# A change to a kernel

A Trainium2 kernel in raw Bass. Each change is traced through the code before it is run; then its result is given, and at the end why.

## The inputs

From the reference program:

~~~python
kernel_name = 'mk_decoder_postln_d1_seqx_r4_c090d8'
~~~

The reference program's inputs, by name, type and shape:

~~~text
x: float32 [4, 512, 512]
ctx_2048: float32 [4, 64, 512]
L0_attn_Wq: float32 [512, 512]
L0_attn_Wk: float32 [512, 512]
L0_attn_Wv: float32 [512, 512]
L0_attn_Wo: float32 [512, 512]
L0_xattn_ln_w: float32 [512]
L0_xattn_ln_b: float32 [512]
L0_xattn_wq: float32 [2048, 512]
L0_xattn_wq_scale: float32 []
L0_xattn_q_in_scale: float32 [512]
L0_xattn_wqx: float32 [2048, 512]
L0_xattn_wqx_scale: float32 []
L0_xattn_qx_in_scale: float32 [512]
L0_xattn_wk: float32 [1024, 512]
L0_xattn_wk_scale: float32 []
L0_xattn_k_in_scale: float32 [512]
L0_xattn_wv: float32 [1024, 512]
L0_xattn_wv_scale: float32 []
L0_xattn_v_in_scale: float32 [512]
L0_xattn_w_kv_x: float32 [2048, 512]
L0_xattn_qln_w: float32 [128]
L0_xattn_qln_b: float32 [128]
L0_xattn_kln_w: float32 [128]
L0_xattn_kln_b: float32 [128]
L0_xattn_qxln_w: float32 [128]
L0_xattn_qxln_b: float32 [128]
L0_xattn_kxln_w: float32 [128]
L0_xattn_kxln_b: float32 [128]
L0_xattn_wproj: float32 [512, 4096]
L0_xattn_proj_w_scale: float32 []
L0_xattn_proj_in_scale: float32 []
L0_xattn_proj_smooth: float32 [4096]
L0_ffn_w_gate_up: float32 [4096, 512]
L0_ffn_w_down: float32 [512, 2048]
~~~

## The kernel

This version passes the check below. Parts that the changes do not touch are left out, as marked.

~~~python
from contextlib import ExitStack
import concourse.bass as bass
from concourse import mybir
F32 = mybir.dt.float32
F16 = mybir.dt.float16
BF16 = mybir.dt.bfloat16
U16 = mybir.dt.uint16
ALU = mybir.AluOpType
ACT = mybir.ActivationFunctionType
AX = mybir.AxisListType
RADD = bass.bass_isa.ReduceOp.add
RMAX = bass.bass_isa.ReduceOp.max
P = 128
NB = 4
S = 512
D = 512
KT = D // P
ST = S // P
NG = 8
SC = 64
F = 2048
FT = F // P
EPS = 1e-5
# ... lines 24 to 27 left out
Q, QX, K, V = range(4)
WPART = ((Q,), (QX,), (K, V))
WCOL = {Q: 0, QX: 256, K: 512, V: 640}
# ... lines 31 to 33 left out
KVPART = ((0,), (1, 2), (3,), ())
# ... lines 35 to 37 left out
    def do(self, ins):
        ins.then_inc(self.sem, 1)
        self.n += 1
    def sync(self):
        self.eng.wait_ge(self.sem, self.base + self.n)
def build(nc, a, out):
    ctx = ExitStack()
    with ctx:
        def sem(name):
            return ctx.enter_context(nc.semaphore(name))
        def sb(stack, name, shape, dt=F32):
            return stack.enter_context(nc.sbuf_tensor(name, shape, dt))
        bank = [ctx.enter_context(nc.psum_tensor(f"bank{i}", [P, 512], F32)) for i in range(8)]
        S0, S1, T0, T1, OB, P0, P1, MB = bank
        SB_, TB_ = [S0, S1], [T0, T1]
        MBh = MB[:, :].bitcast(BF16)
        x1 = sb(ctx, "x1", [P, NB * ST, D])
# ... lines 55 to 70 left out
        pscale = sb(ctx, "pscale", [P, 1])
        smT = sb(ctx, "smT", [P, NG, 4])
        rsT = sb(ctx, "rsT", [P, NG, 4])
        cst = sb(ctx, "cst", [P, 6, 8])
        CPOW = cst[:, 4, 0:7]
# ... lines 76 to 80 left out
        winv = sb(ctx, "winv", [P, 2])
        bnB = sb(ctx, "bnB", [P, 7, 6])
        mvB = sb(ctx, "mvB", [P, 7, 2])
# ... lines 84 to 89 stand in the diff
        rstd = sb(ctx, "rstd", [P, ST])
        yb0 = sb(ctx, "yb0", [P, D], BF16)
        yb = sb(ctx, "yb", [P, 2, D], BF16)
        ymag = sb(ctx, "ymag", [P, D], BF16)
        yck = sb(ctx, "yck", [P, 2, D], BF16)
        ysum = sb(ctx, "ysum", [P, D], BF16)
# ... lines 96 to 98 left out
        Wq, Wk, Wv, Wo = (sb(stA, f"W{c}", [P, KT, D]) for c in "qkvo")
        xT = sb(stA, "xT", [P, 2, KT, S])
        qm = sb(stA, "qm", [P, ST, D])
        kA = sb(stA, "kA", [P, ST, D])
        vT = sb(stA, "vT", [P, KT, S])
        pA = sb(stA, "pA", [P, KT, D])
        xn = sb(stA, "xn", [P, ST, D])
# ... lines 106 to 110 left out
        stB = ExitStack()
        wst = sb(stB, "wst", [P, 2, KT, 256])
        whq = sb(stB, "whq", [P, 2, KT, 512], F16)
        wlq = sb(stB, "wlq", [P, 2, KT, 512], F16)
        whk = sb(stB, "whk", [P, KT, 256], F16)
        wlk = sb(stB, "wlk", [P, KT, 256], F16)
        wpst = sb(stB, "wpst", [P, 4, D])
# ... lines 118 to 124 stand in the diff
        kxr = sb(stB, "kxr", [P, P])
        VB = sb(stB, "VB", [P, 4, 256])
        kxn = sb(stB, "kxn", [P, P])
        qT = sb(stB, "qT", [P, 4, S])
        kT = sb(stB, "kT", [P, S])
        kxT = sb(stB, "kxT", [P, P])
        pr = sb(stB, "pr", [P, 2, S])
        prT = sb(stB, "prT", [P, 2, ST, 2, P])
        px = sb(stB, "px", [P, ST, 2, SC])
        pxT = sb(stB, "pxT", [P, ST, P])
        nmx = sb(stB, "nmx", [P, ST, 2])
        su = sb(stB, "su", [P, ST, 4])
        ri = sb(stB, "ri", [P, 2])
        xmx = sb(stB, "xmx", [P, ST, 2])
        rix = sb(stB, "rix", [P, ST, 2])
        cq = sb(stB, "cq", [P, 2, D], BF16)
        wa = sb(stB, "wa", [P, (W1 + W2)])
        stB.close()
# ... lines 143 to 149 left out
        xib = sb(stC, "xib", [P, D], BF16)
        xiT = sb(stC, "xiT", [P, 2, KT, P], BF16)
        hs = sb(stC, "hs", [P, 2, D])
# ... lines 153 to 156 left out
        yo = sb(stC, "yo", [P, 2, D])
# ... lines 158 to 165 left out
        names = """small_loaded x_loaded w_loadedq w_loadedk w_loadedv w_loadedo ctx_loaded
            wkx_loaded wpst_loaded
            ident_set insc_ready hlq_ready insc_max smax_ready gain_ready
            dve_own pool_own
            qA_made kA_made sA_made vA_made mA_made yA_made xA_turned
            qA_out kA_out pA_exp vA_out mA_out xA_out
# ... lines 172 to 178 stand in the diff
            xi_added xi_made xit_made xit_out gu_made silu_done h_made hr_added hb_ready ht_made ht_out dn_made y_ready
            varX_ready varY_ready rstdX_ready rstdY_ready yo_ready""".split()
# ... lines 181 to 186 left out
        TT = NB * NG
# ... lines 188 to 191 left out
        def split_weights(g, c, k):
            if c in (K, V):
                lo = WCOL[c] - WCOL[K]
                return whk[:, k, lo:lo + P], wlk[:, k, lo:lo + P]
            lo = WCOL[c]
            return whq[:, g % 2, k, lo:lo + 256], wlq[:, g % 2, k, lo:lo + 256]
        def staged(part, c, k):
            lo = WCOL[c] - WCOL[WPART[part % 3][0]]
            return wst[:, part % 2, k, lo:lo + WIDE[c]]
# ... lines 201 to 203 left out
        def _(sp):
            def load_xT(b, slot):
                sp.dma_start(xT[:, slot], a["xT"][b].rearrange("(k p) n -> p k n", p=P)).then_inc(xt_loaded[slot], 16)
# ... lines 207 to 213 left out
            for b in range(NB):
                sp.dma_start(x1[:, b * ST:(b + 1) * ST], a["x"][b].rearrange("(t p) n -> p t n", p=P)).then_inc(s["x_loaded"], 16)
# ... lines 216 to 221 left out
            def load_proj(part):
                if part >= 2:
                    sp.wait_ge(s["wl_ready"], 2 * (part - 1))
                lo = WCOL[WPART[part % 3][0]]
                sp.dma_start(wst[:, part % 2], ktile(a["wcat"][part // 3])[:, :, lo:lo + 256]).then_inc(wst_loaded[part % 2], 16)
            def load_context(g):
                if g:
                    sp.wait_ge(s["kvx_made"], 2 * g)
                sp.dma_start(wkx[:], a["wkvx"][g].rearrange("(k p) n -> p k n", p=P)).then_inc(s["wkx_loaded"], 16)
# ... lines 231 to 234 left out
            def copy_vx(u):
                even, odd = (2 * u) % 4, (2 * u + 1) % 4
                sp.wait_ge(s["kvx_out"], u + 1)
# ... lines 238 to 268 left out
            sp.wait_ge(s["proj_q_made"], 4 * TT)
            sp.wait_ge(s["proj_kv_made"], 3 * TT)
# ... lines 271 to 292 left out
        def _(pe):
            mm = nc.tensor.matmul
# ... lines 295 to 306 left out
            def stage_a(b, slot, first):
                pe.wait_ge(xt_loaded[slot], 16 * (b // 2) + 16)
                if first:
                    pe.wait_ge(s["w_loadedq"], 16)
                for i in range(ST):
                    if not first:
                        pe.wait_ge(s["yA_added"], ST * b + (i + 1 - ST))
                    product(bank[i][:], lambda k: xT[:, slot, k, i * P:(i + 1) * P], lambda k: Wq[:, k, :]).then_inc(s["qA_made"], 1)
# ... lines 315 to 318 left out
                for i in range(ST):
                    pe.wait_ge(s["qA_out"], ST * b + i + 1)
                    product(bank[i][:], lambda k: xT[:, slot, k, i * P:(i + 1) * P], lambda k: Wk[:, k, :]).then_inc(s["kA_made"], 1)
# ... lines 322 to 328 left out
                for f in range(KT):
                    product(bank[f][:], lambda k: Wv[:, k, f * P:(f + 1) * P], lambda k: xT[:, slot, k, :]).then_inc(s["vA_made"], 1)
# ... lines 331 to 343 left out
            def project(dst, c, n, j):
                b = n % NB
                for k in range(KT):
                    for m, w in enumerate(split_weights(n // NB, c, k)):
                        ins = mm(dst, XQ[:, c, k, b * S + j * P:b * S + (j + 1) * P], w,
# ... lines 349 to 354 stand in the diff
                    ins = project(P0[:, 256 * i:256 * i + 256], c, n, j)
                ins.then_inc(s["proj_q_made"], 1)
            def proj_kv(n, part):
                if 3 * n + part:
                    pe.wait_ge(s["kv_out"], 3 * n + part)
                if n % NB == 0 and part == 0:
                    pe.wait_ge(s["wl_ready"], 6 * (n // NB) + 6)
                if part == 0:
                    pe.wait_ge(s["kvx_out"], n // 2 + 1)
                    if n >= 2:
                        pe.wait_ge(s["kxt_out"], (n - 1) // 2 + 1)
                for i, j in enumerate(KVPART[part]):
                    for c, lo in ((K, 0), (V, P)):
                        ins = project(P1[:, 256 * i + lo:256 * i + lo + P], c, n, j)
                ins.then_inc(s["proj_kv_made"], 1)
            def kvx(u):
                for k in range(KT):
                    ins = mm(P1[:, 0:256], cT[:, k, (u % 2) * P:(u % 2 + 1) * P], wkx[:, k, :], start=(k == 0), stop=(k == KT - 1))
                ins.then_inc(s["kvx_made"], 1)
            def turn_q(n, j):
                pe.wait_ge(s["nq_ready"], 4 * n + j + 1)
                for h in range(4):
# ... lines 377 to 389 stand in the diff
                n, st = T // ST, T % ST
# ... lines 391 to 396 stand in the diff
                if st == 0:
                    pe.wait_ge(s["pxt_out"], n + 1)
                    pe.wait_ge(s["vx_copied"], 32 * (n // 2) + 32)
                for h in range(2):
                    ins = mm(OB[:, (2 + h) * P:(3 + h) * P], VB[:, n % 4, h * P:(h + 1) * P], pxT[:, st, :], start=True, stop=True)
# ... lines 402 to 409 stand in the diff
            pe.wait_ge(s["xq_ready"], KT * (NB - 1))
            pe.wait_ge(s["ctx_loaded"], 16)
# ... lines 412 to 419 stand in the diff
                if j:
                    if j > 1:
                        pe.wait_ge(s["qt_out"], j - 1)
                    turn_q(0, j - 1)
            pe.wait_ge(s["qt_out"], 3)
            turn_k(0)
            turn_kx(0)
            def pair(g, b, first, last):
                n = 4 * g + b
                nxt = not (last and b == 3)
                for st in range(ST):
                    T = 4 * n + st
                    if st == 0:
                        pe.wait_ge(s["kt_out"], n + 1)
                    for h in range(2):
                        if T:
                            pe.wait_ge(s["exp_done"], 2 * T + (h - 1))
                        if h == 0:
                            pe.wait_ge(s["qt_out"], 4 * n + st + 1)
                        mm(SB_[h][:], qT[:, h, st * P:(st + 1) * P], kT[:, :], start=True, stop=True).then_inc(s["scores_made"], 1)
                    if st == 1:
                        pe.wait_ge(s["px_scaled"], n + 1)
                        pe.wait_ge(s["pt_out"], 2 * T - 1)
# ... lines 443 to 468 stand in the diff
                            pe.wait_ge(s["pxt_out"], n + 1)
                        elif T:
                            pe.wait_ge(s["pt_out"], 2 * T + (h - 1))
# ... lines 472 to 474 left out
                        if h == 0 and st == 0:
                            pe.wait_ge(s["qt_out"], 4 * n + 3)
                            turn_q(n, 3)
                        if h == 0 and st in (1, 2) and nxt:
                            if st == 1:
                                pe.wait_ge(s["xs_sub"], n + 1)
                            else:
                                pe.wait_ge(s["qt_out"], 4 * n + 4 + 1)
# ... lines 483 to 507 stand in the diff
                            for h in range(2):
                                ins = mm(MB[:, (t * 2 + h) * SC:(t * 2 + h + 1) * SC], qT[:, 2 + h, t * P:(t + 1) * P],
                                         kxT[:, (b % 2) * SC:(b % 2 + 1) * SC], start=True, stop=True)
                        ins.then_inc(s["xs_made"], 1)
# ... lines 512 to 520 stand in the diff
            for g in range(1, NG - 1):
                for b in range(NB):
                    pair(g, b, False, False)
            for b in range(NB):
# ... lines 525 to 531 stand in the diff
            def turn_x(t, par):
                pe.wait_ge(s["xi_made"], t + 1)
                if par or not (isinstance(t, int) and t == 0):
# ... lines 535 to 538 left out
            def gate_up(t, par, first):
                pe.wait_ge(s["xit_out"], t + 1)
                for j in range(4):
                    for half in range(2):
# ... lines 543 to 548 left out
                        col = half * F + j * D
                        for k in range(KT):
                            ins = mm(dst[:], xiT[:, par, k, :], wgu[:, k, col:col + D], start=(k == 0), stop=(k == KT - 1))
# ... lines 552 to 571 left out
            pe.wait_ge(s["acc_done"], LT)
# ... lines 573 to 588 left out
        def _(act):
            act_f = nc.scalar.activation
            def copy(dst, src):
                return act_f(dst, src, ACT.Copy)
            def x_out(b):
                for k in range(KT):
# ... lines 595 to 597 left out
                    act_f(xL[:, k, :], bank[4 + k][:], ACT.Identity, bias=lnc[:, 1, k:k + 1], scale=lnc[:, 0, k:k + 1]).then_inc(s["xA_out"], 1)
            act.wait_ge(s["small_loaded"], 16 * 5)
            for b in range(NB):
                for i in range(ST):
                    act.wait_ge(s["qA_made"], ST * b + i + 1)
                    copy(qm[:, i, :], bank[i][:]).then_inc(s["qA_out"], 1)
                if b:
                    x_out(b - 1)
                for i in range(ST):
                    act.wait_ge(s["kA_made"], ST * b + i + 1)
                    copy(kA[:, i, :], bank[i][:]).then_inc(s["kA_out"], 1)
                for e in range(KT):
                    act.wait_ge(s["maxA_ready"], KT * b + e + 1)
                    act_f(pA[:, e, :], bank[4 + e][:], ACT.Exp, bias=mxA[:, e:e + 1], scale=0.25, accum_out=suA[:, e:e + 1]).then_inc(s["pA_exp"], 1)
                for f in range(KT):
                    act.wait_ge(s["vA_made"], KT * b + f + 1)
                    copy(vT[:, f, :], bank[f][:]).then_inc(s["vA_out"], 1)
                for f in range(KT):
                    act.wait_ge(s["mA_made"], KT * b + f + 1)
                    copy(qm[:, f, :], bank[4 + f][:]).then_inc(s["mA_out"], 1)
            x_out(NB - 1)
            def split_high(part, ks):
                act.wait_ge(wst_loaded[part % 2], 16 * (part // 2) + 16)
                for c in WPART[part % 3]:
                    for k in ks:
                        ins = act_f(split_weights(part // 3, c, k)[0], staged(part, c, k), ACT.Copy, scale=srel[:, c, k:k + 1])
                ins.then_inc(s["wh_ready"], 1)
            def rows_proj(g):
                act.wait_ge(s["wpst_loaded"], 16 * g + 16)
# ... lines 627 to 643 stand in the diff
                for half in range(2):
                    lo = half * SC
                    ins = copy(VB[lo:lo + SC, (2 * u + half) % 4, half * P:(half + 1) * P], P1[lo:lo + SC, P:2 * P])
                ins.then_inc(s["kvx_out"], 1)
            def qt_out(n, j):
                act.wait_ge(s["qt_made"], 4 * n + j + 1)
                for c in range(2):
                    ins = act_f(qT[:, 2 * c:2 * c + 2, j * P:(j + 1) * P], MB[:, c * 256:(c + 1) * 256].rearrange("p (h s) -> p h s", h=2),
                                ACT.Identity, scale=hlq[:, 2 * c:2 * c + 1], bias=hlq[:, 2 * c + 1:2 * c + 2])
                ins.then_inc(s["qt_out"], 1)
            def kt_out(n):
                act.wait_ge(s["kt_made"], n + 1)
                act_f(kT[:, :], MB[:, :], ACT.Identity, scale=hln[:, 2:3], bias=hln[:, 3:4]).then_inc(s["kt_out"], 1)
            def kxt_out(u):
                act.wait_ge(s["kxt_made"], u + 1)
                act_f(kxT[:, :], P1[:, 256:256 + P], ACT.Identity, scale=hln[:, 6:7], bias=hln[:, 7:8]).then_inc(s["kxt_out"], 1)
# ... lines 660 to 662 left out
            for part in range(3):
                split_high(part, (0, 1))
                split_high(part, (2, 3))
# ... lines 666 to 672 stand in the diff
            kxt_out(0)
            act.wait_ge(s["gain_ready"], 1)
            rows_proj(0)
            def sum_abs(g, b, n, first):
# ... lines 677 to 679 left out
                act_f(wa[:, 0:W1], wa[:, 0:W1], ACT.Abs, accum_out=asum[:, b, 0:1])
                act_f(wa[:, W1:W1 + W2], wa[:, W1:W1 + W2], ACT.Abs, accum_out=asum[:, b, 1:2]).then_inc(s["abs_made"], 1)
            def ob_out(T):
# ... lines 683 to 685 left out
                for c in range(4):
                    ins = act_f(yb[:, T % 2, c * P:(c + 1) * P], OB[:, c * P:(c + 1) * P], ACT.Copy, scale=rsT[:, T // 16, c:c + 1])
                ins.then_inc(s["ob_out"], 1)
            def pair(g, b, first, last):
                n = 4 * g + b
                nxt = not (last and b == 3)
                for st in range(ST):
                    T = 4 * n + st
                    for h in range(2):
                        act.wait_ge(s["max_ready"], 2 * T + h + 1)
                        if T:
                            act.wait_ge(s["pt_made"], 2 * T + (h - 1))
                        act_f(pr[:, h, :], SB_[h][:], ACT.Exp, bias=nmx[:, st, h:h + 1], accum_out=su[:, st, h:h + 1]).then_inc(s["exp_done"], 1)
# ... lines 699 to 712 stand in the diff
                            act.wait_ge(s["av_made"], T - 1)
                        copy(prT[:, st % 2, :, h, :], TB_[h][:].rearrange("p (t s) -> p t s", t=ST)).then_inc(s["pt_out"], 1)
                        if h == 0 and st == 0:
                            qt_out(n, 3)
                        if h == 0 and st in (1, 2) and nxt:
                            qt_out(n + 1, st - 1)
                        if h == 1 and st == 3 and nxt:
                            qt_out(n + 1, 2)
                    if st == 2:
                        if nxt and b % 2:
                            kxt_out((n + 1) // 2)
# ... lines 724 to 729 left out
                    if st == 0:
                        if nxt and b % 2:
                            kvx_out((n + 1) // 2)
# ... lines 733 to 739 stand in the diff
                for b in range(NB):
                    pair(g, b, False, False)
            for b in range(NB):
                pair(NG - 1, b, False, True)
            LT = 4 * TT
            ob_out(LT - 1)
            NT = NB * ST
            def xt_out(t, par):
                act.wait_ge(s["xit_made"], t + 1)
                copy(xiT[:, par, :, :], MBh[:, 0:512].rearrange("p (c s) -> p c s", c=4)).then_inc(s["xit_out"], 1)
            def xi_out(t, par):
                act.wait_ge(s["xi_added"], t + 1)
                if par or not (isinstance(t, int) and t == 0):
                    act.wait_ge(s["xit_made"], t)
                act_f(xib[:], xi[:], ACT.Copy, bias=-INT_ROUND).then_inc(s["xi_made"], 1)
            def silu(t, par, j, first=False):
# ... lines 756 to 758 left out
                act_f(hs[:, j % 2, :], bank[(2 * j) % 4][:], ACT.Silu, scale=am2[:, par, 0:1]).then_inc(s["silu_done"], 1)
            def hb_out(t, j, first):
# ... lines 761 to 763 left out
                act_f(hb[:, j * D:(j + 1) * D], hi_[:, j * D:(j + 1) * D], ACT.Copy, bias=-INT_ROUND).then_inc(s["hb_ready"], 1)
            def h_out(t, first):
                for u in range(2):
# ... lines 767 to 769 left out
                    copy(hT[:, 8 * u:8 * u + 8, :], bank[4 + u][:, :].bitcast(BF16).rearrange("p (c s) -> p c s", c=8)).then_inc(s["ht_out"], 1)
            for c in range(12):
                act.wait_ge(s["tern_scaled"], c + 1)
                act_f(tern(c), wch[:, c % NCH, :], ACT.Copy, bias=-INT_ROUND).then_inc(s["tern_int"], 1)
# ... lines 774 to 799 left out
        def _(dve):
# ... lines 801 to 840 left out
            v.tensor_scalar(geps[:], gain[:], EPS, None, ALU.mult).then_inc(s["hlq_ready"], 1)
            v.tensor_scalar(rsT[:, :, 0:2], rsT[:, :, 0:2], vgain[:, 0:1], None, ALU.mult).then_inc(s["gain_ready"], 1)
# ... lines 843 to 864 left out
            for b in range(NB):
# ... lines 866 to 868 left out
                for e in range(KT):
# ... lines 870 to 872 left out
                    v.tensor_scalar(mxA[:, e:e + 1], riA[:, e:e + 1], -0.25, None, ALU.mult).then_inc(s["maxA_ready"], 1)
                for e in range(KT):
# ... lines 875 to 877 left out
                    v.tensor_scalar(pA[:, e, :], pA[:, e, :], riA[:, e:e + 1], None, ALU.mult).then_inc(s["pA_scaled"], 1)
# ... lines 879 to 881 left out
                for i in range(ST):
                    dve.wait_ge(s["yA_made"], ST * b + i + 1)
                    v.tensor_tensor(x1[:, b * ST + i, :], bank[i][:], x1[:, b * ST + i, :], ALU.add).then_inc(s["yA_added"], 1)
                dve.wait_ge(s["yA_added"], ST * b + ST)
                ln_rows(lambda t: x1[:, b * ST + t, :], lambda t: x1[:, b * ST + t, :], None, False, 2 * b + 1)
                own.sync()
                ln_rows(lambda t: x1[:, b * ST + t, :], lambda t: xn[:, t, :], s["xn_ready"], True, 2 * b + 2)
            def split_low(part, half):
                dve.wait_ge(s["wh_ready"], 2 * part + half + 1)
                for c in WPART[part % 3]:
                    for k in (2 * half, 2 * half + 1):
                        wh, wl = split_weights(part // 3, c, k)
                        ins = v.scalar_tensor_tensor(out=wl, in0=staged(part, c, k), scalar=srel[:, c, k:k + 1],
# ... lines 895 to 903 stand in the diff
                        dve.wait_ge(s["kv_out"], 3 * n + j + 1)
                    v.bn_stats(bnB[:, 4 + i, :], KV[:, par, t, 0:P])
                    slots.append(4 + i)
                if j == 0 and n % 2 == 0:
                    dve.wait_ge(s["kvx_out"], n // 2 + 1)
                    v.bn_stats(bnB[:, 6, :], kxr[:, :])
                    slots.append(6)
                own.do(v.memset(pad[:], 0.0))
                own.sync()
# ... lines 913 to 928 stand in the diff
                    own.do(v.reciprocal(ri[:, h:h + 1], su[:, st, h:h + 1]))
                    own.sync()
                    v.tensor_scalar(pr[:, h, :], pr[:, h, :], ri[:, h:h + 1], None, ALU.mult).then_inc(s["pr_scaled"], 1)
            def round_terms(T):
                par = T % 2
                dve.wait_ge(s["ob_out"], T + 1)
                own.do(v.tensor_scalar(yb[:, par], yb[:, par], FP8_MAX, -FP8_MAX, ALU.min, ALU.max))
                own.sync()
                own.do(v.tensor_scalar(ymag[:].bitcast(U16), yb[:, par].bitcast(U16), 0x7F80, None, ALU.bitwise_and))
                own.sync()
                own.do(v.tensor_scalar(yck[:, par], ymag[:], FP8_TINY, FP8_ROUND, ALU.max, ALU.mult))
                own.sync()
                own.do(v.tensor_tensor(ysum[:], yb[:, par], yck[:, par], ALU.add))
                own.sync()
                if T >= 2:
                    dve.wait_ge(s["out_made"], T - 1)
                v.tensor_tensor(cq[:, par, :], ysum[:], yck[:, par], ALU.subtract).then_inc(s["cq_ready"], 1)
            def accumulate(T, slot):
                dve.wait_ge(s["out_made"], T + 1)
                v.scalar_tensor_tensor(out=x1[:, slot, :], in0=P0[:, :], scalar=pscale[:, 0:1], in1=x1[:, slot, :],
                                       op0=ALU.mult, op1=ALU.add).then_inc(s["acc_done"], 1)
            dve.wait_ge(s["yA_made"], ST * NB)
            dve.wait_ge(s["wh_ready"], 1)
            own.do(v.memset(mvB[:], 0.0))
            own.sync()
            for part in range(3):
                split_low(part, 0)
                split_low(part, 1)
            for j in range(4):
# ... lines 958 to 990 stand in the diff
                        xs = MB[:, :].rearrange("p (t h s) -> p t h s", h=2, t=ST)
                        own.do(v.tensor_reduce(xmx[:, :, :], xs, AX.X, ALU.max))
                        own.sync()
                        v.tensor_tensor(px[:].rearrange("p t h s -> p (t h) s"), MB[:, :].rearrange("p (u s) -> p u s", s=SC),
                                        xmx[:].rearrange("p t h -> p (t h)").unsqueeze(2).to_broadcast([P, 2 * ST, SC]),
                                        ALU.subtract).then_inc(s["xs_sub"], 1)
                        dve.wait_ge(s["xexp_done"], n + 1)
                        own.do(v.tensor_reduce(su[:, :, 2:4], px[:, :, :, :], AX.X, ALU.add))
                        own.sync()
                        own.do(v.reciprocal(rix[:], su[:, :, 2:4]))
                        own.sync()
                        v.tensor_tensor(px[:].rearrange("p t h s -> p (t h) s"), px[:].rearrange("p t h s -> p (t h) s"),
                                        rix[:].rearrange("p t h -> p (t h)").unsqueeze(2).to_broadcast([P, 2 * ST, SC]),
                                        ALU.mult).then_inc(s["px_scaled"], 1)
                        if nxt:
                            head_stats(n + 1, 0, (b + 1) % 2)
            for b in range(NB):
                pair(0, b, True, False)
            for g in range(1, NG - 1):
                for b in range(NB):
                    pair(g, b, False, False)
            for b in range(NB):
                pair(NG - 1, b, False, True)
            LT = 4 * TT
            dve.wait_ge(s["abs_added"], NG)
            v.tensor_reduce(asum2[:], asum1[:].rearrange("p b w -> p w b"), AX.X, ALU.add).then_inc(s["abs_ready"], 1)
            accumulate(LT - 3, 13)
            round_terms(LT - 1)
            accumulate(LT - 2, 14)
            dve.wait_ge(s["absum_ready"], 1)
            own.do(v.tensor_scalar(wsc[:, 0:1], asum3[:, 0:1], 1.0 / (2 * F * D), EPS, ALU.mult, ALU.max))
            own.do(v.tensor_scalar(wsc[:, 1:2], asum3[:, 1:2], 1.0 / (F * D), EPS, ALU.mult, ALU.max))
            own.sync()
            own.do(v.reciprocal(winv[:], wsc[:]))
            own.sync()
            accumulate(LT - 1, 15)
            dve.wait_ge(s["acc_done"], LT)
            NT = NB * ST
            def stats(src, slot, done):
                own.do(v.bn_stats(bnC[:, slot, :], src))
                own.sync()
                v.memset(padC[:], 0.0)
                v.bn_aggr(mvC[:, slot, :], bnC[:, slot, :]).then_inc(done, 1)
            def scales(par, w, wait=None):
                own.do(v.tensor_scalar(am[:, w, 1:2], am[:, w, 0:1], EPS, 1.0 / 127.0, ALU.max, ALU.mult))
                own.sync()
                own.do(v.reciprocal(am2[:, par, 2 + w:3 + w], am[:, w, 1:2]))
                own.do(v.tensor_scalar(am2[:, par, w:w + 1], am[:, w, 1:2], wsc[:, w:w + 1], None, ALU.mult))
                own.sync()
            def x_stats(t):
                stats(x1[:, t, :], 0, s["varX_ready"])
            def x_prepare(t, par):
# ... lines 1043 to 1051 left out
                v.tensor_scalar(xi[:], x1[:, t, :], am2[:, par, 2:3], INT_ROUND, ALU.mult, ALU.add).then_inc(s["xi_added"], 1)
            def h_make(t, par, j):
                dve.wait_ge(s["gu_made"], 8 * t + 2 * j + 2)
                dve.wait_ge(s["silu_done"], 4 * t + j + 1)
                v.scalar_tensor_tensor(out=hh[:, par, j * D:(j + 1) * D], in0=bank[(2 * j + 1) % 4][:], scalar=am2[:, par, 0:1],
                                       in1=hs[:, j % 2, :], op0=ALU.mult, op1=ALU.mult).then_inc(s["h_made"], 1)
# ... lines 1058 to 1062 left out
            def h_round(t, par, j, first):
                if not first:
                    dve.wait_ge(s["hb_ready"], 4 * t + (j - 3))
                v.tensor_scalar(hi_[:, j * D:(j + 1) * D], hh[:, par, j * D:(j + 1) * D], am2[:, par, 3:4], INT_ROUND,
                                ALU.mult, ALU.add).then_inc(s["hr_added"], 1)
            def y_make(t, par):
                dve.wait_ge(s["dn_made"], t + 1)
                v.scalar_tensor_tensor(out=y[:], in0=bank[6][:], scalar=am2[:, par, 1:2], in1=x1[:, t, :],
                                       op0=ALU.mult, op1=ALU.add).then_inc(s["y_ready"], 1)
                dve.wait_ge(s["y_ready"], t + 1)
                stats(y[:], 1, s["varY_ready"])
            def y_out(t, par, stores):
# ... lines 1075 to 1077 left out
                v.tensor_scalar(yo[:, par], y[:], mvC[:, 1, 0:1], rsC[:, 1:2], ALU.subtract, ALU.mult).then_inc(s["yo_ready"], 1)
            def tern_scale(c):
                w = 0 if c < 8 else 1
                dve.wait_ge(chunk_loaded[c % NCH], 16 * (c // NCH + 1))
                v.tensor_scalar(wch[:, c % NCH, :], wch[:, c % NCH, :], winv[:, w:w + 1], INT_ROUND, ALU.mult, ALU.add).then_inc(s["tern_scaled"], 1)
# ... lines 1083 to 1100 left out
            def two_tiles(turn, first, last):
                for par in range(2):
# ... lines 1103 to 1116 left out
                    if not f:
                        stores = turn + (par - 1)
                        y_out(t - 1, 1 - par, None if isinstance(turn, int) and stores == 0 else stores)
                    if not last and not (isinstance(t, int) and t + 3 >= NT):
# ... lines 1121 to 1131 left out
        def _(pool):
            g = nc.gpsimd
            own = Chain(pool, s["pool_own"])
            for m in (identf, identb):
                own.do(g.memset(m[:], 0.0))
            own.sync()
# ... lines 1138 to 1144 stand in the diff
            pool.wait_ge(s["insc_max"], 1)
            g.partition_all_reduce(smax[:], smaxp[:], P, RMAX).then_inc(s["smax_ready"], 1)
            for i in range(2 * NB):
                pool.wait_ge(s["varA_ready"], i + 1)
                own.do(g.tensor_tensor(vE[:], mv[:, :, 1], cst[:, 2, 0:ST], ALU.add))
                own.sync()
                g.tensor_tensor(rstd[:], vE[:], cst[:, 4, 0:ST], ALU.pow).then_inc(s["rstdA_ready"], 1)
# ... lines 1152 to 1159 stand in the diff
                for st in range(ST):
                    T = 4 * n + st
                    if nxt:
# ... lines 1163 to 1179 left out
            def deviation(slot, var, count, done):
# ... lines 1181 to 1183 left out
                g.tensor_tensor(rsC[:, slot:slot + 1], vC[:, slot:slot + 1], cst[:, 4, 0:1], ALU.pow).then_inc(done, 1)
# ... lines 1185 to 1236 left out
~~~

## The check

Each version is built for the chip and then run in the instruction-level simulator with its race detector on. The run must end, and the outputs must be finite and agree with the reference within bounds. A version can fail by a data race, a semaphore race, a deadlock, NaN or inf, wrong values, a read of memory that it has not written, or a refusal by the build. The simulator fills memory that was never written with NaN and refuses most reads of bytes that still belong to an earlier tile. The race detector takes semaphore waits and drains, with what follows from them, as order. Queue order serves between TensorE's matmuls and transposes, except in the row-tile case below; on another engine it does not order a compute instruction's write after an earlier compute instruction's read, whatever the distance. It also counts as data races, when nothing orders them, two engines on one PSUM bank and 32-partition quadrant, reads included; two matmuls from different row tiles of one tiling mode into one bank and quadrant; and two Pool instructions in which different Q7 cores both read or both write the same 16 partitions, the cores being counted from each operand's start partition. A wait on an engine's compute instruction covers its earlier compute instructions. Most reads of SBUF or PSUM bytes last written under another tensor's name are refused, padding included.

## Change 1, to the kernel above

~~~diff
--- before.py
+++ after.py
@@ -84,6 +84,8 @@
         pad = sb(ctx, "pad", [P, 1])
         gvar = sb(ctx, "gvar", [P, 7])
         rdev = sb(ctx, "rdev", [P, 7])
+        nbias = sb(ctx, "nbias", [P, 4])
+        nmean = sb(ctx, "nmean", [P, 4])
         mv = sb(ctx, "mv", [P, ST, 2])
         bnA = sb(ctx, "bnA", [P, ST, 6])
         vE = sb(ctx, "vE", [P, ST])
@@ -118,7 +120,6 @@
         wp = sb(stB, "wp", [P, 4, D], BF16)
         wkx = sb(stB, "wkx", [P, KT, 256])
         cT = sb(stB, "cT", [P, KT, NB * SC])
-        raw = sb(stB, "raw", [P, D])
         nq = sb(stB, "nq", [P, 2, D])
         KV = sb(stB, "KV", [P, 2, ST, 256])
         kn = sb(stB, "kn", [P, ST, P])
@@ -172,7 +173,7 @@
             maxA_ready pA_scaled yA_added varA_ready rstdA_ready xn_ready xq_ready
             scores_made proj_q_made proj_kv_made kvx_made av_made pt_made qt_made kt_made kxt_made
             xs_made pxt_made out_made
-            max_ready exp_done raw_out kv_out kvx_out qt_out kt_out kxt_out ob_out pt_out pxt_out xexp_done
+            max_ready exp_done kn_ready kv_out kvx_out qt_out kt_out kxt_out ob_out pt_out pxt_out xexp_done
             bn_ready stats_ready nq_ready pr_scaled xs_sub px_scaled cq_ready acc_done
             wh_ready wl_ready wp_ready vx_cleared vx_copied
             abs_loaded abs_made abs_added abs_ready absum_ready tern_scaled tern_int tern_made
@@ -349,6 +350,8 @@
                                  start=(k == 0 and m == 0), stop=(k == KT - 1 and m == 1))
                 return ins
             def proj_q(n, j):
+                if 4 * n + j:
+                    pe.wait_ge(s["nq_ready"], 4 * n + j)
                 for i, c in enumerate((Q, QX)):
                     if n % NB == 0 and j == 0:
                         pe.wait_ge(s["wl_ready"], 6 * (n // NB) + 2 * (i + 1))
@@ -377,13 +380,13 @@
                     ins = nc.tensor.transpose(MB[:, h * P:(h + 1) * P], nq[:, j % 2, h * P:(h + 1) * P], identf[:])
                 ins.then_inc(s["qt_made"], 1)
             def turn_k(n):
-                pe.wait_ge(s["nq_ready"], 4 * n + 3)
+                pe.wait_ge(s["kn_ready"], 3 * n + 3)
                 for t in range(ST):
                     ins = nc.tensor.transpose(MB[:, t * P:(t + 1) * P], kn[:, t, :], identf[:])
                 ins.then_inc(s["kt_made"], 1)
             def turn_kx(n):
                 pe.wait_ge(s["ident_set"], 2)
-                pe.wait_ge(s["nq_ready"], 4 * n + 1)
+                pe.wait_ge(s["kn_ready"], 3 * n + 1)
                 pe.wait_ge(s["kv_out"], 3 * n + 3)
                 nc.tensor.transpose(P1[:, 256:256 + P], kxn[:, :], identf[:]).then_inc(s["kxt_made"], 1)
             def av(T):
@@ -391,6 +394,8 @@
                 pe.wait_ge(s["pt_out"], 2 * T + 2)
                 if T:
                     pe.wait_ge(s["ob_out"], T)
+                if T >= 2:
+                    pe.wait_ge(s["acc_done"], T - 1)
                 for t in range(ST):
                     mm(OB[:, 0:2 * P], KV[:, n % 2, t, P:2 * P], prT[:, st % 2, t, :, :].rearrange("p h s -> p (h s)"),
                        start=(t == 0), stop=(t == ST - 1))
@@ -402,8 +407,9 @@
                 ins.then_inc(s["av_made"], 1)
             def project_out(T):
                 pe.wait_ge(s["cq_ready"], T + 1)
+                pe.wait_ge(s["ob_out"], min(T + 2, 4 * TT))
                 for c in range(4):
-                    ins = mm(P0[:, :], cq[:, T % 2, c * P:(c + 1) * P], wp[:, c, :], start=(c == 0), stop=(c == 3))
+                    ins = mm(OB[:, :], cq[:, T % 2, c * P:(c + 1) * P], wp[:, c, :], start=(c == 0), stop=(c == 3))
                 ins.then_inc(s["out_made"], 1)
             pe.wait_ge(s["xA_out"], KT * NB)
             pe.wait_ge(s["yA_added"], ST * NB)
@@ -412,8 +418,6 @@
             pe.wait_ge(s["wkx_loaded"], 16)
             kvx(0)
             for j in range(4):
-                if j:
-                    pe.wait_ge(s["raw_out"], j)
                 if j < 3:
                     proj_kv(0, j)
                 proj_q(0, j)
@@ -443,26 +447,22 @@
                         for t in range(ST):
                             ins = nc.tensor.transpose(T0[:, t * P:(t + 1) * P], px[:, t, :, :].rearrange("p h c -> p (h c)"), identf[:])
                         ins.then_inc(s["pxt_made"], 1)
-                    def next_proj():
-                        if T >= 3:
-                            pe.wait_ge(s["acc_done"], T - 2)
-                        if st < 3:
-                            proj_kv(n + 1, st)
-                        pe.wait_ge(s["raw_out"], 4 * n + 4 + st)
-                        proj_q(n + 1, st)
-                    if nxt and st in (1, 3):
-                        next_proj()
+                    if nxt and st in (1, 2):
+                        proj_kv(n + 1, st)
                     if T:
                         av(T - 1)
-                    if nxt and st == 2:
-                        next_proj()
+                    if nxt and st:
+                        proj_q(n + 1, st)
+                    if nxt and st == 0 and b % 2 == 0:
+                        proj_kv(n + 1, 0)
+                    if nxt and st == 0 and b % 2:
+                        pe.wait_ge(s["kv_out"], 3 * n + 3)
+                        if b == 3:
+                            pe.wait_ge(s["wkx_loaded"], 16 * g + 32)
+                        kvx((n + 1) // 2)
                     if nxt and st == 3:
                         pe.wait_ge(s["qt_out"], 4 * n + 4 + 2)
                         turn_k(n + 1)
-                    if st == 0 and T >= 2:
-                        pe.wait_ge(s["acc_done"], T - 2)
-                        pe.wait_ge(s["raw_out"], 4 * n + 4)
-                        project_out(T - 2)
                     for h in range(2):
                         pe.wait_ge(s["pr_scaled"], 2 * T + h + 1)
                         if st == 1 and h == 0:
@@ -483,25 +483,14 @@
                             turn_q(n + 1, st - 1)
                     if st == 2 and nxt and b % 2:
                         turn_kx(n + 1)
-                    if st and T >= 2:
+                    if T >= 2:
                         if b == 0 and st == 2:
                             pe.wait_ge(s["wp_ready"], g + 1)
-                        if T >= 3:
-                            pe.wait_ge(s["acc_done"], T - 2)
-                        pe.wait_ge(s["raw_out"], 4 * n + 4 + (st + 1 if nxt else 0))
                         project_out(T - 2)
                     if st == 3 and nxt:
                         pe.wait_ge(s["kt_out"], n + 2)
                         turn_q(n + 1, 2)
                     if st == 0:
-                        if nxt:
-                            if b % 2:
-                                pe.wait_ge(s["kv_out"], 3 * n + 3)
-                                if b == 3:
-                                    pe.wait_ge(s["wkx_loaded"], 16 * g + 32)
-                                kvx((n + 1) // 2)
-                            else:
-                                proj_kv(n + 1, 0)
                         pe.wait_ge(s["qt_out"], 4 * n + 4)
                         pe.wait_ge(s["kxt_out"], n // 2 + 1)
                         for t in range(ST):
@@ -512,9 +501,6 @@
                         if nxt:
                             if b % 2:
                                 proj_kv(n + 1, 0)
-                            if T >= 2:
-                                pe.wait_ge(s["acc_done"], T - 1)
-                            pe.wait_ge(s["raw_out"], 4 * n + 4)
                             proj_q(n + 1, 0)
             for b in range(NB):
                 pair(0, b, True, False)
@@ -525,7 +511,6 @@
                 pair(NG - 1, b, False, True)
             LT = 4 * TT
             av(LT - 1)
-            pe.wait_ge(s["acc_done"], LT - 2)
             project_out(LT - 2)
             pe.wait_ge(s["acc_done"], LT - 1)
             project_out(LT - 1)
@@ -627,17 +612,16 @@
                 for c in range(4):
                     ins = copy(wp[:, c, :], wpst[:, c, :])
                 ins.then_inc(s["wp_ready"], 1)
-            def raw_kv(n, j, par):
-                act.wait_ge(s["proj_q_made"], 4 * n + j + 1)
-                if not (isinstance(n, int) and 4 * n + j == 0):
-                    act.wait_ge(s["nq_ready"], 4 * n + j)
-                copy(raw[:, :], P0[:, :]).then_inc(s["raw_out"], 1)
-                kv_copy(n, j, par)
-            def kv_copy(n, part, par):
-                if KVPART[part]:
-                    act.wait_ge(s["proj_kv_made"], 3 * n + part + 1)
-                    lo, hi = KVPART[part][0], KVPART[part][-1] + 1
-                    copy(KV[:, par, lo:hi, :].rearrange("p t c -> p (t c)"), P1[:, 0:256 * (hi - lo)]).then_inc(s["kv_out"], 1)
+            def q_norm(n, j):
+                act.wait_ge(s["stats_ready"], 4 * n + j + 1)
+                for h in range(4):
+                    ins = act_f(nq[:, j % 2, h * P:(h + 1) * P], P0[:, h * P:(h + 1) * P], ACT.Identity,
+                                scale=rdev[:, h:h + 1], bias=nbias[:, h:h + 1])
+                ins.then_inc(s["nq_ready"], 1)
+            def kv_copy(n, part):
+                act.wait_ge(s["proj_kv_made"], 3 * n + part + 1)
+                lo, hi = KVPART[part][0], KVPART[part][-1] + 1
+                copy(KV[:, n % 2, lo:hi, :].rearrange("p t c -> p (t c)"), P1[:, 0:256 * (hi - lo)]).then_inc(s["kv_out"], 1)
             def kvx_out(u):
                 act.wait_ge(s["kvx_made"], u + 1)
                 copy(kxr[:, :], P1[:, 0:P])
@@ -666,7 +650,9 @@
             act.wait_ge(s["vx_cleared"], 1)
             kvx_out(0)
             for j in range(4):
-                raw_kv(0, j, 0)
+                if j < 3:
+                    kv_copy(0, j)
+                    q_norm(0, j)
                 if j:
                     qt_out(0, j - 1)
             kt_out(0)
@@ -699,14 +685,16 @@
                     if st == 1:
                         act.wait_ge(s["pxt_made"], n + 1)
                         copy(pxT[:, :, :].rearrange("p t s -> p (t s)"), T0[:, :]).then_inc(s["pxt_out"], 1)
-                    if nxt and st in (1, 3):
-                        raw_kv(n + 1, st, (b + 1) % 2)
+                    if st == 0:
+                        q_norm(n, 3)
+                    elif nxt:
+                        q_norm(n + 1, st - 1)
+                    if nxt and st in (1, 2):
+                        kv_copy(n + 1, st)
                     if T:
                         ob_out(T - 1)
                     if nxt and st == 3:
                         kt_out(n + 1)
-                    if nxt and st == 2:
-                        raw_kv(n + 1, st, (b + 1) % 2)
                     for h in range(2):
                         act.wait_ge(s["pt_made"], 2 * T + h + 1)
                         if h == 0 and T >= 2:
@@ -733,7 +721,7 @@
                         act.wait_ge(s["xs_sub"], n + 1)
                         act_f(px[:, :, :, :], px[:, :, :, :], ACT.Exp).then_inc(s["xexp_done"], 1)
                         if nxt:
-                            raw_kv(n + 1, 0, (b + 1) % 2)
+                            kv_copy(n + 1, 0)
             for b in range(NB):
                 pair(0, b, True, False)
             for g in range(1, NG - 1):
@@ -895,9 +883,9 @@
                                                      in1=wh, op0=ALU.mult, op1=ALU.subtract)
                 ins.then_inc(s["wl_ready"], 1)
             def head_stats(n, j, par):
-                dve.wait_ge(s["raw_out"], 4 * n + j + 1)
+                dve.wait_ge(s["proj_q_made"], 4 * n + j + 1)
                 for h in range(4):
-                    v.bn_stats(bnB[:, h, :], raw[:, h * P:(h + 1) * P])
+                    v.bn_stats(bnB[:, h, :], P0[:, h * P:(h + 1) * P])
                 slots = list(range(4))
                 for i, t in enumerate(KVPART[j]):
                     if i == 0:
@@ -913,16 +901,13 @@
                 for h in slots:
                     ins = v.bn_aggr(mvB[:, h, :], bnB[:, h, :])
                 ins.then_inc(s["bn_ready"], 1)
-            def head_norm(n, j, par):
+            def k_norm(n, j, par):
                 dve.wait_ge(s["stats_ready"], 4 * n + j + 1)
                 if j == 0 and n % 2 == 0:
                     v.tensor_scalar(kxn[:, :], kxr[:, :], mvB[:, 6, 0:1], rdev[:, 6:7], ALU.subtract, ALU.mult)
                 for i, t in enumerate(KVPART[j]):
-                    v.tensor_scalar(kn[:, t, :], KV[:, par, t, 0:P], mvB[:, 4 + i, 0:1], rdev[:, 4 + i:5 + i], ALU.subtract, ALU.mult)
-                for h in range(4):
-                    ins = v.tensor_scalar(nq[:, j % 2, h * P:(h + 1) * P], raw[:, h * P:(h + 1) * P], mvB[:, h, 0:1], rdev[:, h:h + 1],
-                                          ALU.subtract, ALU.mult)
-                ins.then_inc(s["nq_ready"], 1)
+                    ins = v.tensor_scalar(kn[:, t, :], KV[:, par, t, 0:P], mvB[:, 4 + i, 0:1], rdev[:, 4 + i:5 + i], ALU.subtract, ALU.mult)
+                ins.then_inc(s["kn_ready"], 1)
             def scale_rows(T, st):
                 for h in range(2):
                     dve.wait_ge(s["exp_done"], 2 * T + h + 1)
@@ -958,33 +943,27 @@
                 quant_x(NB - 1, j)
                 head_stats(0, j, 0)
                 if j < 3:
-                    head_norm(0, j, 0)
+                    k_norm(0, j, 0)
             def pair(g, b, first, last):
                 n = 4 * g + b
                 nxt = not (last and b == 3)
                 for st in range(ST):
                     T = 4 * n + st
-                    if T >= 3 and st != 1:
+                    if T >= 3:
                         accumulate(T - 3, (4 * b + st - 3) % 16)
                     for h in range(2):
                         dve.wait_ge(s["scores_made"], 2 * T + h + 1)
                         v.tensor_reduce(nmx[:, st, h:h + 1], SB_[h][:], AX.X, ALU.max, negate=True).then_inc(s["max_ready"], 1)
-                    if st == 0:
-                        head_norm(n, 3, b % 2)
-                    elif nxt:
-                        head_norm(n + 1, st - 1, (b + 1) % 2)
+                    if nxt and st:
+                        k_norm(n + 1, st - 1, (b + 1) % 2)
                     scale_rows(T, st)
-                    if nxt and st in (1, 3):
-                        head_stats(n + 1, st, (b + 1) % 2)
                     if T:
                         round_terms(T - 1)
-                    if nxt and st == 2:
+                    if nxt and st:
                         head_stats(n + 1, st, (b + 1) % 2)
                     if b < 3 and not last and st == 3:
                         split_low(3 * (g + 1) + b, 0)
                     if st == 0:
-                        if T >= 2:
-                            accumulate(T - 2, (4 * b - 2) % 16)
                         if b and not last:
                             split_low(3 * (g + 1) + b - 1, 1)
                         dve.wait_ge(s["xs_made"], n + 1)
@@ -1138,7 +1117,7 @@
             for m in (identf, identb):
                 g.affine_select(out=m[:], in_=m[:], compare_op=ALU.not_equal, fill=1.0, base=0, pattern=[[-1, P]],
                                 channel_multiplier=1).then_inc(s["ident_set"], 1)
-            for i, c in enumerate((32.0, 1.0 / P, EPS, 0.5, -0.5)):
+            for i, c in enumerate((32.0, 1.0 / P, EPS, 0.5, -0.5, -1.0)):
                 own.do(g.memset(cst[:, i, :], c))
             own.do(g.memset(asum1[:], 0.0))
             own.sync()
@@ -1152,8 +1131,13 @@
             def deviations(tile):
                 pool.wait_ge(s["bn_ready"], tile + 1)
                 own.do(g.tensor_tensor(gvar[:], mvB[:, :, 1], geps[:], ALU.add))
-                own.sync()
-                g.tensor_tensor(rdev[:], gvar[:], CPOW, ALU.pow).then_inc(s["stats_ready"], 1)
+                own.do(g.tensor_tensor(nmean[:], mvB[:, 0:4, 0], cst[:, 5, 0:4], ALU.mult))
+                own.sync()
+                if tile:
+                    pool.wait_ge(s["nq_ready"], tile)
+                own.do(g.tensor_tensor(rdev[:], gvar[:], CPOW, ALU.pow))
+                own.sync()
+                g.tensor_tensor(nbias[:], nmean[:], rdev[:, 0:4], ALU.mult).then_inc(s["stats_ready"], 1)
             def pair(gr, b, first, last):
                 n = 4 * gr + b
                 nxt = not (last and b == 3)
~~~

### Trace

1. The diff, hunk by hunk.
   - Two SBUF tensors `nbias`, `nmean` [P,4] come in.
   - `raw` [P,D] goes.
   - Semaphore `raw_out` goes and `kn_ready` comes.
   - `proj_q` waits `nq_ready`.
   - `turn_k` and `turn_kx` wait `kn_ready`.
   - `av` waits `acc_done`.
   - `project_out` writes bank OB instead of P0 and waits `ob_out`.
   - PE's `pair` is reordered: `proj_kv`, `kvx`, `proj_q`, `project_out`. The old `acc_done` and `raw_out` waits go.
   - ACT: `q_norm` reads P0 and writes `nq`; `kv_copy` stands alone.
   - DVE: `head_stats` reads P0, `k_norm` handles keys only, and `accumulate` is called once per step from T=3.
   - Pool: `cst[:,5]` is set to -1, and `deviations` makes `nmean`, `rdev`, `nbias`.

2. Space and operands. `raw` frees 2048 bytes per partition and the two small tensors take 32 bytes. `cst` is [P,6,8], so index 5 exists. Its memset is followed by `own.sync()`. ACT reads PSUM with [P,1] scale and bias from SBUF, and DVE `bn_stats` reads one PSUM input. Pool touches only SBUF. The Trainium skill allows all of these accesses.

3. P0 between PE, DVE and ACT in the query path. Can `proj_q(n,j)` overwrite P0 too early?
   - It waits `nq_ready` >= 4n+j, the previous tile's `q_norm`.
   - `q_norm` waits `stats_ready` 4n+j+1, which follows `bn_ready`, which follows the DVE reads.
   - So PE write, DVE read and ACT read are serial. For tile 5 that is `proj_q_made` 6, `bn_ready` 6, `stats_ready` 6, `nq_ready` 6, and then tile 6 writes. Closed.

4. Pool buffers.
   - `rdev` and `nbias` for tile t follow `pool.wait_ge(s["nq_ready"], tile)`, so ACT's reads are done.
   - DVE's `k_norm` reads of `rdev[:,4:7]` precede the next `head_stats`, and its `bn_ready` covers them.
   - `nmean` for tile t+1 is rewritten after `bn_ready` t+2. That needs `proj_q_made` t+2, hence `nq_ready` t+1, hence `stats_ready` t+1, which the old read of `nmean` increments.
   - `mvB` is safe even at j=3, where `k_norm` is absent: `head_stats(1,0)` needs `proj_q_made` 5, `nq_ready` 4, `stats_ready` 4. Closed.

5. `nq` and `kn`.
   - `q_norm(n+1,0)` rewrites slot 0 after ACT has run `qt_out(n,2)`, which waited for that transpose.
   - `q_norm(0,2)` in the prologue follows `qt_out(0,0)`. `q_norm(n,3)` follows `qt_out(n,1)`.
   - `kn_ready` rises three times per n, so `turn_k` at 3n+3 and `turn_kx` at 3n+1 count correctly.

6. P1. Early `kvx` at odd b waits `kv_out` 3n+3. Early `proj_kv(n+1,0)` at even b waits `kv_out` 3(n+1) and also `kxt_out`. At n=1 (b=1) `kvx(1)` waits 6, and ACT's `kvx_out(1)` precedes `kv_copy(2,0)`. At n=2, `proj_kv(3,0)` waits `kxt_out` (3-1)//2+1 = 2, so the read of P1[256:384] is over. Closed.

7. Does the order deadlock?
   - Prologue: `proj_q(0,1)` waits `nq_ready` 1. ACT gives it after `kv_copy(0,0)`, `stats_ready` 1 and the DVE statistics. `proj_q(0,3)` waits 3, given by the `j < 3` loop. `deviations(3)` waits 3 as well.
   - Middle step T=6 (n=1, st=2): PE does scores, `proj_kv(2,2)`, `av(5)` (needs `acc_done` 4), then `proj_q(2,2)` (needs `nq_ready` 10).
   - DVE begins the step with `accumulate(3)`, giving `acc_done` 4. It needs `out_made` 4 from PE step 5.
   - ACT gives `q_norm(2,1)`, `nq_ready` 10, after its exps. It needs `stats_ready` 10, from `head_stats(2,1)` in DVE step 5.
   - `project_out(4)` waits `ob_out` 6, given after `av(5)`.
   - Tail: `project_out(LT-2)` waits `ob_out` LT, and `project_out(LT-1)` waits `acc_done` LT-1. No cycle shows.

8. OB. `av(T)` writes after `ob_out` T and `acc_done` T-1. `project_out(T-2)` at step T writes after `ob_out` T, so ACT's read of `av(T-1)` is over. The full OB bank now holds the output projection of tile T-2. Who reads it?

9. The reader is `accumulate`, which no hunk alters:
   `v.scalar_tensor_tensor(out=x1[:, slot, :], in0=P0[:, :], scalar=pscale[:, 0:1], in1=x1[:, slot, :],`
   `project_out` now has `ins = mm(OB[:, :], cq[...], wp[...])`. The reader waits `out_made` for a write to OB and then reads P0. The only printed writer of P0 in the attention loop is `project(P0[:, 256 * i:256 * i + 256], c, n, j)`. The projection in OB is never added to `x1`; the next `av` overwrites it.

10. Is that stray P0 read also a race or bank conflict? First trip, DVE step T=3, `accumulate(0)`:
   - It waits `out_made` 1, from `project_out(0)` in PE step 2. That comes after `proj_q(1,2)` on the same queue, so the write to P0 is finished.
   - The next writer `proj_q(1,3)` follows `av(2)`, which waits `acc_done` 1, that is this read.
   - ACT's earlier `q_norm(1,1)` was waited for by `proj_q(1,2)`. The next, `q_norm(1,2)`, follows the exp that waits `max_ready` 7, and DVE issues that maximum after `accumulate(0)`; the wait covers it.

11. The awkward trip is st=1, T=5, `accumulate(2)`. `project_out(2)` in PE step 4 comes before `proj_q(2,0)`, so could that matmul collide? DVE's previous step ended with `head_stats(2,0)`, which waited `proj_q_made` 9, so the write is complete. `proj_q(2,1)` comes after `av(4)`, which waits `acc_done` 3. `q_norm(2,0)` comes after an exp waiting `max_ready` 11, issued after `accumulate(2)`. Ordered too.
   At st=0, T=4, `accumulate(1)` follows `out_made` 2, which comes after `proj_q(1,3)`. `q_norm(1,3)` comes after exps of step 4. Ordered. In the last pair no `proj_q` follows and only `q_norm(n,3)` reads P0, at st 0 after the exps.

12. What values result? At T=3 P0 holds the raw projection of query tile (1,2), columns Q and QX. `x1[:,0]` gains `pscale` times that instead of attention output times `wp`. The same happens for all 128 tiles. P0 was written under its own name and is finite, so this is no NaN and no unwritten read. Slots `(4*b + st - 3) % 16` are right, so only the addend is wrong. The later normalisation cannot recover the missing attention term.

13. Weighing. Printed waits keep the queues alive and order every examined P0 and OB access. The certain fault on every schedule is the unmoved reader: `project_out` fills OB while `accumulate` adds P0. A race on P0 is the lesser possibility and steps 10 and 11 close it. The forecast is finite outputs that disagree with the reference.

Verdict before the run: it gives wrong values (chance of passing: 3 in 100).

### Result

The version failed with a data race.

~~~text
PsumBankConflict: PSUM bank conflict (core 0): PE WRITE(bank6) and the earlier Activation READ(bank6) both use PSUM bank 6, partitions 0-31, and nothing orders them: the earlier instruction is Activation instruction #138 and engine PE is only synchronized with Activation instructions through #137.
Prior Instruction I-12733 : ACT Activation wait:S[kxt_made]>=1 out=[dt.float32@kxT_set:[[128, 128], [1, 128]]] in=[dt.float32@bank6_set+256:[[512, 128], [1, 128]], dt.float32@hln_set+7:[[8, 128], [1, 1]], dt.float32@hln_set+6:[[8, 128], [1, 1]], 0] func=ActivationFunctionType.Identity  update:S[kxt_out]++1
Current Instruction I-1047 :  PE Matmult wait:S[kvx_out]>=1 out=[dt.float32@bank6_set:[[512, 128], [1, 128]]] in=[dt.float16@whk_set:[[1024, 128], [1, 128]], dt.bfloat16@XQ_set+16896:[[32768, 128], [1, 128]]] start_tensor_calc=True stop_tensor_calc=False tile_size=(128, 128) tile_position=(0, 0) 
~~~

## Trying a fix

Bank 6 is P1. The earlier instruction is ACT's `kxt_out(0)`, whose read of `P1[:, 256:256 + P]` waits `kxt_made` 1. The current one is PE's: XQ offset 16896 = 2*8192 + 512 gives c = K, k = 0, b = 1, j = 0 (likely layout), so it is `proj_kv(1, 0)`. Its `kvx_out` 1 and `kv_out` 3 precede that read on ACT, and `if n >= 2:` skips the `kxt_out` wait. Formerly it stood after the `pr_scaled` waits, which follow ACT's exps and so the read; the added `if nxt and st == 0 and b % 2 == 0:` hoists it above them. Step 6 examined n = 3, not n = 1. The repair must wait `kxt_out` (1-1)//2+1 = 1, and the guard in `proj_kv` is the place. Step 9's reader is also wrong: `accumulate` must read OB.

~~~diff
--- before.py
+++ after.py
@@ -365,5 +365,5 @@
                 if part == 0:
                     pe.wait_ge(s["kvx_out"], n // 2 + 1)
-                    if n >= 2:
+                    if n:
                         pe.wait_ge(s["kxt_out"], (n - 1) // 2 + 1)
                 for i, j in enumerate(KVPART[part]):
@@ -931,5 +931,5 @@
             def accumulate(T, slot):
                 dve.wait_ge(s["out_made"], T + 1)
-                v.scalar_tensor_tensor(out=x1[:, slot, :], in0=P0[:, :], scalar=pscale[:, 0:1], in1=x1[:, slot, :],
+                v.scalar_tensor_tensor(out=x1[:, slot, :], in0=OB[:, :], scalar=pscale[:, 0:1], in1=x1[:, slot, :],
                                        op0=ALU.mult, op1=ALU.add).then_inc(s["acc_done"], 1)
             dve.wait_ge(s["yA_made"], ST * NB)
~~~

The wait for `kxt_out` 1 needs only `turn_kx(0)`, already queued in the prologue, so it adds no cycle. Reading OB delivers the projection that `out_made` announces; `av(T)` waits `acc_done` T-1 before it overwrites that bank, and `project_out(LT - 1)` waits LT-1. ACT's `ob_out` reads lie on the far side of PE waits. No space changes. The remaining risk is a left-out ACT or Pool line that relied on the old order; the printed waits make a pass likely. Chance of passing: 86 in 100.

The patched version passed the check.

The run confirms both edits together: the bank conflict no longer stops it, and the outputs agree with the reference. Neither edit was run alone, so the `accumulate` hunk rests on the code and was not separately proven; the patched version was not run on a chip. The patch cures the fault with one wait, for `proj_kv(1, 0)` alone, and keeps the early call. It gives up only that call's freedom to overlap `kxt_out(0)`.

## Why change 1 failed

The deciding rule is in the Trainium skill's PSUM page as well as in the check: two engines on one bank and quadrant must be ordered, even on disjoint columns (here 0:128 against 256:384). By that page an actual overlap on a chip raises `PSUM_COLLISION`, and the reader mostly gets wrong data. Whether the two would meet in time was not run.

The trace in hindsight. Step 6 went wrong. It said that `proj_kv(n+1,0)` at even b waits `kv_out` "and also `kxt_out`", then tested only `kvx(1)` and `proj_kv(3,0)`, and closed. The first trip at T=0 was never traced. Its newest wait on ACT is `kt_out` 1, and ACT issues `kxt_out(0)` right after `kt_out(0)`. Step 13's claim that the printed waits order the accesses speaks only of P0 and OB; P1 was left on step 6's word, so its forecast of finite outputs missed the race.

Step 9's fault is real in the code, and the patched version mends it. The race comes at T=0, before any `accumulate`, so it stopped the run first; the wrong values were not run.

To carry over. When a matmul into a shared PSUM bank is moved earlier, run its first call by hand and list the waits that remain before it, noting any guard such as `if n >= 2` that skips one; a wait it used to inherit from intervening work (here `pr_scaled`) may be all that covered another engine's read, even on disjoint columns.
